# A change to a kernel

A Trainium2 kernel in Tile for eight cores. Each change is traced through the code before it is run; then its result is given, and at the end why.

## The inputs

From the reference program:

~~~python
kernel_name = 'mk_seq_preln_d1_jaxref_r2_cea20f'
~~~

The reference program's inputs, by name, type and shape, before any split over the cores:

~~~text
L0_attn_x: bfloat16 [4, 2048, 512]
L0_attn_ocr_context: bfloat16 [4, 1024, 512]
L0_attn_Wq: bfloat16 [512, 512]
L0_attn_bq: bfloat16 [512]
L0_attn_Wk: bfloat16 [512, 512]
L0_attn_bk: bfloat16 [512]
L0_attn_Wv: bfloat16 [512, 512]
L0_attn_bv: bfloat16 [512]
L0_attn_Wo: bfloat16 [512, 512]
L0_attn_bo: bfloat16 [512]
L0_attn_ocr_bias: bfloat16 [512]
L0_ffn_weight: bfloat16 [512, 512]
L0_ffn_bias: bfloat16 [512]
~~~

## The kernel

This version passes the check below.

~~~python
import math
from collections import deque
from contextlib import ExitStack
import ml_dtypes
import numpy as np
import concourse.bass as bass
from concourse import mybir
BF = mybir.dt.bfloat16
F32 = mybir.dt.float32
I32 = mybir.dt.int32
AF = mybir.ActivationFunctionType
ALU = mybir.AluOpType
AX = mybir.AxisListType
PSUM = bass.MemoryType.PSUM
D = 512
SCALE = 1.0 / math.sqrt(32.0)
BAND = 0.1
EPS = 1e-5
def input_shard_spec():
    return {}
def _band_table():
    m = np.ones((128, 132), np.float32)
    for k in range(128):
        m[k, k:k + 5] = math.exp(BAND)
    return m.astype(ml_dtypes.bfloat16)
def _edge_table():
    t = np.ones((8, 128, 4), np.float32)
    e = math.exp(BAND)
    for r in range(8):
        if r % 2 == 0:
            t[r, 0, 0] = t[r, 0, 1] = t[r, 1, 1] = e
        else:
            t[r, 126, 2] = t[r, 127, 2] = t[r, 127, 3] = e
    return t.reshape(1024, 4).astype(ml_dtypes.bfloat16)
def kernel(tc, ins, outs):
    nc = tc.nc
    out = outs[0][:].flatten_outer_dims()
    xf = ins["L0_attn_x"][:].flatten_outer_dims()
    pid = nc.partition_id()
    other = (pid // 2) * 2048 + (1 - pid % 2) * 1024
    ident_d = nc.inline_tensor(np.eye(128, dtype=ml_dtypes.bfloat16), name="ident_c")
    band_d = nc.inline_tensor(_band_table(), name="band_c")
    edge_d = nc.inline_tensor(_edge_table(), name="edge_c")
    ENG = mybir.EngineType
    with ExitStack() as st:
        cp = st.enter_context(tc.tile_pool(name="const", bufs=1))
        big = st.enter_context(tc.tile_pool(name="big", bufs=1))
        wk = st.enter_context(tc.tile_pool(name="work", bufs=2))
        ep = st.enter_context(tc.tile_pool(name="exp", bufs=4))
        gp = st.enter_context(tc.tile_pool(name="gather", bufs=2))
        sps = st.enter_context(tc.tile_pool(name="sps", bufs=3, space=PSUM))
        ops = st.enter_context(tc.tile_pool(name="ops", bufs=1, space=PSUM))
        mps = st.enter_context(tc.tile_pool(name="mps", bufs=1, space=PSUM))
        xt = {}
        def load_x(t):
            x_t = big.tile([128, D], BF, name=f"x{t}")
            off = pid * 1024 + t * 128 if t < 8 else other + (t - 8) * 128
            nc.sync.dma_start(out=x_t[:], in_=xf[bass.ds(off, 128), :])
            xt[t] = x_t
        wrow = {}
        def load_w(nm, a, eng):
            w = wk.tile([128, D], BF, name="wraw", bufs=14)
            src = ins["L0_ffn_weight" if nm == "f" else f"L0_attn_W{nm}"]
            eng.dma_start(out=w[:], in_=src[a * 128:(a + 1) * 128, :])
            wrow[nm, a] = w
        ident = cp.tile([128, 128], BF, name="ident")
        nc.scalar.dma_start(out=ident[:], in_=ident_d[:, :])
        for nm in "kqv":
            load_w(nm, 0, nc.scalar)
        for t in range(8):
            load_x(t)
        def col(nm, key):
            b = cp.tile([128, 4], BF, name=nm)
            nc.scalar.dma_start(out=b[:], in_=ins[key][:].rearrange("(g p) -> p g", p=128))
            return b
        def rowb(nm, key):
            b = cp.tile([128, D], BF, name=nm)
            nc.sync.dma_start(out=b[:], in_=ins[key][:].partition_broadcast(128))
            return b
        bq = col("bq", "L0_attn_bq")
        ob = col("ob", "L0_attn_ocr_bias")
        bk = col("bk", "L0_attn_bk")
        bv = rowb("bv", "L0_attn_bv")
        band = cp.tile([128, 132], BF, name="band")
        nc.sync.dma_start(out=band[:], in_=band_d[:, :])
        edge = cp.tile([128, 4], BF, name="edge")
        nc.sync.dma_start(out=edge[:], in_=edge_d[bass.ds(pid * 128, 128), :])
        for t in range(8, 16):
            load_x(t)
        bo = rowb("bo", "L0_attn_bo")
        fb = rowb("fb", "L0_ffn_bias")
        for a in range(1, 4):
            for nm in "kqv":
                load_w(nm, a, nc.sync)
        for nm in "of":
            for a in range(4):
                load_w(nm, a, nc.sync)
        ones = cp.tile([128, 32], BF, name="ones")
        nc.vector.memset(ones[:], 1.0)
        mhalf = cp.tile([128, 1], F32, name="mhalf")
        nc.vector.memset(mhalf[:], -0.5)
        bqf = cp.tile([128, 4], F32, name="bqf")
        bkf = cp.tile([128, 4], F32, name="bkf")
        nc.gpsimd.tensor_tensor(bqf[:], bq[:], ob[:], op=ALU.add)
        nc.gpsimd.tensor_copy(bkf[:], bk[:])
        WT = {nm: big.tile([128, 4, D], BF, name=f"WT{nm}") for nm in "kqvof"}
        hT = big.tile([128, 4, 2048], BF, name="hT")
        KT = big.tile([128, 4, 2048], BF, name="KT")
        QT = big.tile([128, 4, 1024], BF, name="QT")
        V = big.tile([128, 16, D], BF, name="V")
        OT = big.tile([128, 4, 1024], BF, name="OT")
        acc = [big.tile([128, 512], F32, name=f"acc{c}") for c in range(4)]
        def misc(shape, dt, pro=False):
            if pro:
                return sps.tile(shape, dt, name="pm", tag="S")
            return mps.tile(shape, dt, name="mm", tag="m")
        def copy(dst, src, eng):
            (nc.scalar.copy if eng == "a" else nc.vector.tensor_copy)(dst, src)
        def transpose4(src, dst, eng="v", pro=False):
            ps = misc([128, 4, 128], BF, pro)
            for i in range(4):
                nc.tensor.transpose(ps[:, i, :], src[:, i * 128:(i + 1) * 128], ident[:])
            copy(dst, ps[:], eng)
        def wt_block(nm, a, eng="v", src=None, pro=False):
            transpose4(wrow[nm, a] if src is None else src, WT[nm][:, :, a * 128:(a + 1) * 128], eng, pro)
        def stats(src, tag, bufs=2):
            s6 = wk.tile([128, 6], F32, name="s6" + tag, bufs=bufs)
            nc.vector.bn_stats(s6[:], src)
            mv = wk.tile([128, 2], F32, name="mv" + tag, bufs=bufs)
            nc.vector.bn_aggr(mv[:], s6[:])
            ve = wk.tile([128, 1], F32, name="ve" + tag, bufs=bufs)
            nc.gpsimd.tensor_scalar(ve[:], mv[:, 1:2], EPS, None, op0=ALU.add)
            rs = wk.tile([128, 1], F32, name="rs" + tag, bufs=bufs)
            nc.gpsimd.tensor_tensor(rs[:], ve[:], mhalf[:], op=ALU.pow)
            return mv, rs
        ln = {}
        def ln_a(t):
            ln[t] = stats(xt[t][:], "a", bufs=4)
        def ln_b(t, eng="v", pro=False):
            mv, rs = ln.pop(t)
            h = wk.tile([128, D], BF, name="h", bufs=3)
            nc.vector.tensor_scalar(h[:], xt[t][:], mv[:, 0:1], rs[:], op0=ALU.subtract, op1=ALU.mult)
            transpose4(h, hT[:, :, t * 128:(t + 1) * 128], eng, pro)
        cur = {}
        def proj_T(nm, g, lo, n, part, pro=False, eng="v"):
            dst, bias = (QT, bqf) if nm == "q" else (KT, bkf)
            if part in (0, None):
                cur[nm] = misc([128, 512], F32, pro)
            ps = cur[nm]
            for i in ((0, 1) if part == 0 else (2, 3) if part == 1 else range(4)):
                nc.tensor.matmul(ps[:, :n], WT[nm][:, i, g * 128:(g + 1) * 128], hT[:, i, lo:lo + n],
                                 start=(i == 0), stop=(i == 3))
            if part != 0:
                if eng == "a":
                    nc.scalar.activation(dst[:, g, lo:lo + n], ps[:, :n], AF.Identity, bias=bias[:, g:g + 1])
                else:
                    nc.vector.tensor_scalar(dst[:, g, lo:lo + n], ps[:, :n], bias[:, g:g + 1], None, op0=ALU.add)
        def proj_V(g, t0, n, part, pro=False):
            if part in (0, None):
                cur["v"] = misc([128, 4, 128], F32, pro)
            ps = cur["v"]
            rng = range(n) if part is None else range(n // 2) if part == 0 else range(n // 2, n)
            for tt in rng:
                for i in range(4):
                    nc.tensor.matmul(ps[:, tt, :], hT[:, i, (t0 + tt) * 128:(t0 + tt + 1) * 128],
                                     WT["v"][:, i, g * 128:(g + 1) * 128], start=(i == 0), stop=(i == 3))
            if part != 0:
                nc.vector.tensor_tensor(V[:, t0:t0 + n, g * 128:(g + 1) * 128], ps[:, :n, :],
                                        bv[:, g * 128:(g + 1) * 128].unsqueeze(1).to_broadcast([128, n, 128]), op=ALU.add)
        Es, Ss = {}, {}
        units = [(c, 0, kp, kp == 0, kp == 3, "A") for c in range(4) for kp in range(4)]
        units += [(c, 0, kp, kp == 4, kp == 7, "B") for c in range(4) for kp in range(4, 8)]
        units += [(c, 1, kp, kp == 0, kp == 7, "") for c in range(4) for kp in range(8)]
        units += [(c, g, kp, kp == 0, kp == 7, "") for c in range(4) for g in (2, 3) for kp in range(8)]
        NU = len(units)
        def qk(u):
            c, g, kp = units[u][:3]
            for hp in range(2):
                S = sps.tile([128, 2, 2, 256], F32, name="S", tag="S")
                Ss[u, hp] = S
            for k in range(2):
                for hh in range(4):
                    nc.tensor.matmul(Ss[u, hh // 2][:, hh % 2, k, :],
                                     KT[32 * hh:32 * hh + 32, g, (2 * kp + k) * 128:(2 * kp + k + 1) * 128],
                                     QT[32 * hh:32 * hh + 32, g, c * 256:(c + 1) * 256], start=True, stop=True)
        def exps(u):
            E = ep.tile([128, 4, 2, 256], BF, name="E")
            Es[u] = E
            for hp in range(2):
                nc.scalar.activation(E[:, hp * 2:hp * 2 + 2], Ss.pop((u, hp))[:], AF.Exp, scale=SCALE)
        def bands(u):
            c, g, kp = units[u][:3]
            E = Es[u]
            for k in range(2):
                kt = 2 * kp + k
                lo, hi = max(kt * 128 - 2, c * 256), min(kt * 128 + 130, c * 256 + 256)
                todo = []
                if kt < 8 and lo < hi:
                    o = lo - (kt * 128 - 2)
                    todo.append((lo - c * 256, hi - c * 256, band[:, o:o + hi - lo]))
                if kt == 8 and c == 3:
                    todo.append((254, 256, edge[:, 0:2]))
                if kt == 15 and c == 0:
                    todo.append((0, 2, edge[:, 2:4]))
                for a, b, m in todo:
                    sl = E[:, :, k, a:b]
                    nc.vector.tensor_tensor(sl, sl, m.unsqueeze(1).to_broadcast([128, 4, b - a]), op=ALU.mult)
        def pv(u):
            c, g, kp, first, last, half = units[u]
            E = Es.pop(u)
            if first:
                cur["o"] = ops.tile([128, 512], F32, name="O")
            O = cur["o"]
            for k in range(2):
                kt = 2 * kp + k
                for hh in range(4):
                    nc.tensor.matmul(O[32 * hh:32 * hh + 32, 0:256], V[:, kt, g * 128 + hh * 32:g * 128 + hh * 32 + 32],
                                     E[:, hh, k, :], start=(first and k == 0), stop=(last and k == 1), skip_group_check=True)
                for hh in range(4):
                    nc.tensor.matmul(O[32 * hh:32 * hh + 32, 256:512], ones[:], E[:, hh, k, :],
                                     start=False, stop=(last and k == 1), skip_group_check=True)
        dq = deque()
        def fin(u):
            c, g, kp, first, last, half = units[u]
            if not last:
                return
            if half == "A":
                nc.vector.tensor_copy(acc[c][:], cur["o"][:])
                return
            if half == "B":
                od = acc[c]
                nc.vector.tensor_tensor(od[:], od[:], cur["o"][:], op=ALU.add)
            else:
                od = wk.tile([128, 512], F32, name="od")
                nc.vector.tensor_copy(od[:], cur["o"][:])
            for q in range(2):
                dq.append(lambda q=q: nc.vector.reciprocal(od[:, 256 + 128 * q:384 + 128 * q], od[:, 256 + 128 * q:384 + 128 * q]))
            dq.append(lambda: nc.vector.tensor_tensor(OT[:, g, c * 256:(c + 1) * 256], od[:, 0:256], od[:, 256:512], op=ALU.mult))
        def quant(src, dst, tag):
            s3 = src.rearrange("p (b k) -> p b k", k=32)
            am = wk.tile([128, 16], F32, name="am" + tag)
            sc = wk.tile([128, 16], F32, name="sc" + tag)
            inv = wk.tile([128, 16], F32, name="inv" + tag)
            y = wk.tile([128, 16, 32], F32, name="y" + tag)
            m = wk.tile([128, 16, 32], F32, name="m" + tag)
            nc.vector.tensor_reduce(am[:], s3, axis=AX.X, op=ALU.max, apply_absolute_value=True)
            nc.vector.tensor_scalar(sc[:], am[:], 1.0 / 7.5, 1e-30, op0=ALU.mult, op1=ALU.max)
            nc.vector.reciprocal(inv[:], sc[:])
            yield
            nc.vector.tensor_tensor(y[:], s3, inv[:].unsqueeze(2).to_broadcast([128, 16, 32]), op=ALU.mult)
            nc.vector.tensor_scalar(m[:].bitcast(I32), y[:].bitcast(I32), 0x7F800000, None, op0=ALU.bitwise_and)
            yield
            nc.vector.tensor_scalar(m[:], m[:], 1.0, 1.5 * 2.0 ** 20, op0=ALU.max, op1=ALU.mult)
            nc.vector.tensor_tensor(y[:], y[:], m[:], op=ALU.add)
            yield
            nc.vector.tensor_tensor(y[:], y[:], m[:], op=ALU.subtract)
            nc.vector.tensor_tensor(dst.rearrange("p (b k) -> p b k", k=32), y[:],
                                    sc[:].unsqueeze(2).to_broadcast([128, 16, 32]), op=ALU.mult)
            yield
        ov = out.rearrange("(r t p) f -> p r t f", r=8, p=128)
        def send(t, mine):
            every = gp.tile([128, 8, D], BF, name="every")
            with tc.collective(replica_groups=[list(range(8))], shared_outs=[every[:]], sems=1) as cc:
                (recv,) = cc.sems
                inc = cc.remote_dma_broadcast_einops(every[:], mine[:], remote_sem=recv, repeat="R p f -> S p R f")
                cc.wait_inc(recv, inc, acquire=[every[:]])
            nc.sync.dma_start(out=ov[:, :, t, :], in_=every[:])
        def ffn(t, pro=False):
            xb = wk.tile([128, D], F32, name="xb")
            nc.gpsimd.tensor_tensor(xb[:], xt[t][:], bo[:], op=ALU.add)
            A = misc([128, 512], F32, pro)
            for g in range(4):
                nc.tensor.matmul(A[:], OT[:, g, t * 128:(t + 1) * 128], WT["o"][:, g, :], start=(g == 0), stop=(g == 3))
                if g == 1:
                    yield 526
            x1 = wk.tile([128, D], F32, name="x1")
            nc.vector.tensor_tensor(x1[:], A[:], xb[:], op=ALU.add)
            mv, rs = stats(x1[:], "f")
            x1b = wk.tile([128, D], F32, name="x1b")
            nc.gpsimd.tensor_tensor(x1b[:], x1[:], fb[:], op=ALU.add)
            yield 526
            h2 = wk.tile([128, D], F32, name="h2")
            nc.vector.tensor_scalar(h2[:], x1[:], mv[:, 0:1], rs[:], op0=ALU.subtract, op1=ALU.mult)
            xd = wk.tile([128, D], BF, name="xd")
            for _ in quant(h2[:], xd[:], "f"):
                yield 0
            xdT = wk.tile([128, 4, 128], BF, name="xdT")
            transpose4(xd, xdT[:], "v", pro)
            yield 264
            F = misc([128, 512], F32, pro)
            for i in range(4):
                nc.tensor.matmul(F[:], xdT[:, i, :], WT["f"][:, i, :], start=(i == 0), stop=(i == 3))
                if i == 1:
                    yield 526
            mine = gp.tile([128, D], BF, name="mine")
            nc.vector.tensor_tensor(mine[:], F[:], x1b[:], op=ALU.add)
            send(t, mine)
            yield 526
        def wf_block(a):
            wd = wk.tile([128, D], BF, name="wd")
            for _ in quant(wrow["f", a][:], wd[:], "f"):
                yield 0
            wt_block("f", a, src=wd)
            yield 264
        def chain(*gens):
            for g_ in gens:
                yield from g_
        def one(fn, cost):
            fn()
            yield cost
        def kv_fill(g, b):
            proj_T("k", g, b * 512, 512, 0)
            yield 526
            proj_T("k", g, b * 512, 512, 1)
            yield 526
            proj_V(g, b * 4, 4, 0)
            yield 528
            proj_V(g, b * 4, 4, 1)
            yield 528
        def q_fill(g, b):
            proj_T("q", g, b * 512, 512, 0)
            yield 526
            proj_T("q", g, b * 512, 512, 1)
            yield 526
        def w_fill(g):
            for nm in "kqv":
                wt_block(nm, g)
                yield 264
        def ln_fill(t0):
            ln_a(t0)
            yield 0
            ln_a(t0 + 1)
            yield 0
            ln_b(t0)
            yield 264
            ln_b(t0 + 1)
            yield 264
        with tc.manual_schedule(engines={ENG.PE, ENG.Activation, ENG.DVE}):
            wt_block("k", 0, "a", pro=True)
            wt_block("q", 0, "a", pro=True)
            for t in range(4):
                ln_a(t)
            for t in range(2):
                ln_b(t, "a" if t % 2 else "v", pro=True)
            wt_block("v", 0, "a", pro=True)
            proj_T("q", 0, 0, 256, None, pro=True, eng="a")
            proj_T("k", 0, 0, 256, None, pro=True)
            qk(0)
            proj_V(0, 0, 2, None)
            fill = []
            def own_rest():
                for t in range(2, 8, 2):
                    ln_b(t)
                    ln_b(t + 1)
                    if t < 6:
                        ln_a(t + 2)
                        ln_a(t + 3)
                    proj_T("k", 0, t * 128, 256, None)
                    proj_V(0, t, 2, None)
                    yield 1000
                    proj_T("q", 0, t * 128, 256, None)
                    yield 526
            fill.append((own_rest(), [0, 1, 1, 2, 2, 11]))
            for t in range(8, 16, 2):
                fill.append((ln_fill(t), 14))
            for b in (2, 3):
                fill.append((kv_fill(0, b), 15 + 2 * (b - 2)))
            for g in (1, 2, 3):
                d = {1: 31, 2: 63, 3: 71}[g]
                fill.append((w_fill(g), d))
                fill.append((q_fill(g, 0), d))
                for b in range(4):
                    fill.append((kv_fill(g, b), d + 2 * b))
                fill.append((q_fill(g, 1), d + 8))
                if g > 1:
                    for a in (2 * g - 4, 2 * g - 3):
                        fill.append((wf_block(a), 80))
            for a in range(4):
                fill.append((one(lambda a=a: wt_block("o", a), 264), 79))
            fq = deque(fill)
            ready = {83: 0, 99: 1, 115: 2}
            def run_fill(u):
                spent = 0
                while fq:
                    gen, dl = fq[0]
                    if isinstance(dl, list):
                        if not dl:
                            fq.popleft()
                            continue
                        if spent >= 500 and dl[0] > u + 1:
                            return
                        spent += max(next(gen), 130)
                        dl.pop(0)
                        continue
                    if spent >= 500 and dl > u + 1:
                        return
                    v = next(gen, None)
                    if v is None:
                        fq.popleft()
                        continue
                    spent += max(v, 260)
            run_fill(-1)
            for u in range(NU):
                exps(u)
                if u in ready:
                    c = ready[u] * 2
                    fq.append((ffn(c), 999))
                    fq.append((ffn(c + 1), 999))
                if u + 1 < NU:
                    qk(u + 1)
                if u > 0:
                    pv(u - 1)
                    fin(u - 1)
                if dq:
                    dq.popleft()()
                bands(u)
                run_fill(u)
            pv(NU - 1)
            fin(NU - 1)
            while fq:
                run_fill(999)
            while dq:
                dq.popleft()()
            ga, gb = ffn(6, True), ffn(7, True)
            alive = [ga, gb]
            while alive:
                for g_ in list(alive):
                    if next(g_, None) is None:
                        alive.remove(g_)
~~~

## The check

Each version is built for the chip and then run in the instruction-level simulator with its race detector on. The run must end, and the outputs must be finite and agree with the reference within bounds. A version can fail by a data race, a semaphore race, a deadlock, NaN or inf, wrong values, a read of memory that it has not written, or a refusal by the build. The simulator fills memory that was never written with NaN and refuses most reads of bytes that still belong to an earlier tile. Tile gives a tile its slot at its first write; tiles of one tag take their slots in the order in which the code first writes them, while other ready work may be reordered; a deadlock over slots is found when the kernel is built.

## Change 1, to the kernel above

~~~diff
--- before.py
+++ after.py
@@ -52,23 +52,17 @@
         ops = st.enter_context(tc.tile_pool(name="ops", bufs=1, space=PSUM))
         mps = st.enter_context(tc.tile_pool(name="mps", bufs=1, space=PSUM))
         xt = {}
-        def load_x(t):
+        def load_x(t, eng):
             x_t = big.tile([128, D], BF, name=f"x{t}")
             off = pid * 1024 + t * 128 if t < 8 else other + (t - 8) * 128
-            nc.sync.dma_start(out=x_t[:], in_=xf[bass.ds(off, 128), :])
+            eng.dma_start(out=x_t[:], in_=xf[bass.ds(off, 128), :])
             xt[t] = x_t
         wrow = {}
         def load_w(nm, a, eng):
-            w = wk.tile([128, D], BF, name="wraw", bufs=14)
+            w = wk.tile([128, D], BF, name="wraw", bufs=7)
             src = ins["L0_ffn_weight" if nm == "f" else f"L0_attn_W{nm}"]
             eng.dma_start(out=w[:], in_=src[a * 128:(a + 1) * 128, :])
             wrow[nm, a] = w
-        ident = cp.tile([128, 128], BF, name="ident")
-        nc.scalar.dma_start(out=ident[:], in_=ident_d[:, :])
-        for nm in "kqv":
-            load_w(nm, 0, nc.scalar)
-        for t in range(8):
-            load_x(t)
         def col(nm, key):
             b = cp.tile([128, 4], BF, name=nm)
             nc.scalar.dma_start(out=b[:], in_=ins[key][:].rearrange("(g p) -> p g", p=128))
@@ -77,39 +71,47 @@
             b = cp.tile([128, D], BF, name=nm)
             nc.sync.dma_start(out=b[:], in_=ins[key][:].partition_broadcast(128))
             return b
-        bq = col("bq", "L0_attn_bq")
-        ob = col("ob", "L0_attn_ocr_bias")
-        bk = col("bk", "L0_attn_bk")
-        bv = rowb("bv", "L0_attn_bv")
-        band = cp.tile([128, 132], BF, name="band")
-        nc.sync.dma_start(out=band[:], in_=band_d[:, :])
-        edge = cp.tile([128, 4], BF, name="edge")
-        nc.sync.dma_start(out=edge[:], in_=edge_d[bass.ds(pid * 128, 128), :])
-        for t in range(8, 16):
-            load_x(t)
-        bo = rowb("bo", "L0_attn_bo")
-        fb = rowb("fb", "L0_ffn_bias")
-        for a in range(1, 4):
-            for nm in "kqv":
-                load_w(nm, a, nc.sync)
-        for nm in "of":
-            for a in range(4):
-                load_w(nm, a, nc.sync)
-        ones = cp.tile([128, 32], BF, name="ones")
-        nc.vector.memset(ones[:], 1.0)
-        mhalf = cp.tile([128, 1], F32, name="mhalf")
-        nc.vector.memset(mhalf[:], -0.5)
-        bqf = cp.tile([128, 4], F32, name="bqf")
-        bkf = cp.tile([128, 4], F32, name="bkf")
-        nc.gpsimd.tensor_tensor(bqf[:], bq[:], ob[:], op=ALU.add)
-        nc.gpsimd.tensor_copy(bkf[:], bk[:])
         WT = {nm: big.tile([128, 4, D], BF, name=f"WT{nm}") for nm in "kqvof"}
         hT = big.tile([128, 4, 2048], BF, name="hT")
         KT = big.tile([128, 4, 2048], BF, name="KT")
         QT = big.tile([128, 4, 1024], BF, name="QT")
         V = big.tile([128, 16, D], BF, name="V")
         OT = big.tile([128, 4, 1024], BF, name="OT")
-        acc = [big.tile([128, 512], F32, name=f"acc{c}") for c in range(4)]
+        acc = [big.tile([128, 512], F32, name=f"acc{c}") for c in range(3)]
+        ident = cp.tile([128, 128], BF, name="ident")
+        band = cp.tile([128, 132], BF, name="band")
+        edge = cp.tile([128, 4], BF, name="edge")
+        load_x(0, nc.sync)
+        load_x(1, nc.sync)
+        nc.scalar.dma_start(out=ident[:], in_=ident_d[:, :])
+        for nm in "kqv":
+            load_w(nm, 0, nc.scalar)
+        bk = col("bk", "L0_attn_bk")
+        bq = col("bq", "L0_attn_bq")
+        ob = col("ob", "L0_attn_ocr_bias")
+        for t in range(2, 4):
+            load_x(t, nc.sync)
+        bv = rowb("bv", "L0_attn_bv")
+        nc.sync.dma_start(out=band[:], in_=band_d[:, :])
+        nc.sync.dma_start(out=edge[:], in_=edge_d[bass.ds(pid * 128, 128), :])
+        for t in range(4, 16):
+            load_x(t, nc.sync)
+        bo = rowb("bo", "L0_attn_bo")
+        fb = rowb("fb", "L0_ffn_bias")
+        for nm in "qkvo":
+            lo = 0 if nm == "o" else 128
+            for i in range(4):
+                nc.sync.dma_start_transpose(out=WT[nm][:, i, lo:], in_=ins[f"L0_attn_W{nm}"][lo:, i * 128:(i + 1) * 128])
+        for a in range(4):
+            load_w("f", a, nc.sync)
+        zero = cp.tile([128, D], BF, name="zero")
+        nc.vector.memset(zero[:], 0.0)
+        ones = cp.tile([128, 32], BF, name="ones")
+        nc.vector.memset(ones[:], 1.0)
+        mhalf = cp.tile([128, 2], F32, name="mhalf")
+        nc.vector.memset(mhalf[:], -0.5)
+        bqf = cp.tile([128, 4], F32, name="bqf")
+        bkf = cp.tile([128, 4], F32, name="bkf")
         def misc(shape, dt, pro=False):
             if pro:
                 return sps.tile(shape, dt, name="pm", tag="S")
@@ -123,56 +125,77 @@
             copy(dst, ps[:], eng)
         def wt_block(nm, a, eng="v", src=None, pro=False):
             transpose4(wrow[nm, a] if src is None else src, WT[nm][:, :, a * 128:(a + 1) * 128], eng, pro)
-        def stats(src, tag, bufs=2):
-            s6 = wk.tile([128, 6], F32, name="s6" + tag, bufs=bufs)
-            nc.vector.bn_stats(s6[:], src)
-            mv = wk.tile([128, 2], F32, name="mv" + tag, bufs=bufs)
-            nc.vector.bn_aggr(mv[:], s6[:])
-            ve = wk.tile([128, 1], F32, name="ve" + tag, bufs=bufs)
-            nc.gpsimd.tensor_scalar(ve[:], mv[:, 1:2], EPS, None, op0=ALU.add)
-            rs = wk.tile([128, 1], F32, name="rs" + tag, bufs=bufs)
-            nc.gpsimd.tensor_tensor(rs[:], ve[:], mhalf[:], op=ALU.pow)
+        def stats(srcs, tag):
+            n = len(srcs)
+            mv = wk.tile([128, n, 2], F32, name="mv" + tag, bufs=3)
+            for j, src in enumerate(srcs):
+                s6 = wk.tile([128, 6], F32, name="s6" + tag, bufs=3)
+                nc.vector.bn_stats(s6[:], src)
+                nc.vector.bn_aggr(mv[:, j, :], s6[:])
+            rs = wk.tile([128, n], F32, name="rs" + tag, bufs=3)
+            nc.gpsimd.scalar_tensor_tensor(rs[:], mv[:, :, 1], EPS, mhalf[:, :n], op0=ALU.add, op1=ALU.pow)
             return mv, rs
-        ln = {}
-        def ln_a(t):
-            ln[t] = stats(xt[t][:], "a", bufs=4)
-        def ln_b(t, eng="v", pro=False):
-            mv, rs = ln.pop(t)
-            h = wk.tile([128, D], BF, name="h", bufs=3)
-            nc.vector.tensor_scalar(h[:], xt[t][:], mv[:, 0:1], rs[:], op0=ALU.subtract, op1=ALU.mult)
-            transpose4(h, hT[:, :, t * 128:(t + 1) * 128], eng, pro)
+        hs = {}
+        def ln(p, eng):
+            mv, rs = stats([xt[2 * p][:], xt[2 * p + 1][:]], "a")
+            h = wk.tile([128, 2, D], BF, name="h", bufs=4)
+            for j in range(2):
+                eng.tensor_scalar(h[:, j, :], xt[2 * p + j][:], mv[:, j, 0:1], rs[:, j:j + 1], op0=ALU.subtract, op1=ALU.mult)
+            hs[p] = h
+        def lnT(p, eng="v"):
+            h = hs.pop(p)
+            ps = misc([128, 4, 256], BF, True)
+            for j in range(2):
+                for i in range(4):
+                    nc.tensor.transpose(ps[:, i, j * 128:(j + 1) * 128], h[:, j, i * 128:(i + 1) * 128], ident[:])
+            copy(hT[:, :, p * 256:(p + 1) * 256], ps[:], eng)
         cur = {}
-        def proj_T(nm, g, lo, n, part, pro=False, eng="v"):
+        def mm4(ps, lhsT, rhs, start, stop):
+            for j in range(4):
+                nc.tensor.matmul(ps[32 * j:32 * j + 32], lhsT[:, 32 * j:32 * j + 32], rhs, start=start, stop=stop,
+                                 skip_group_check=True)
+        def proj_T(nm, g, lo, n, part=None, pro=False, eng="v"):
             dst, bias = (QT, bqf) if nm == "q" else (KT, bkf)
             if part in (0, None):
                 cur[nm] = misc([128, 512], F32, pro)
             ps = cur[nm]
             for i in ((0, 1) if part == 0 else (2, 3) if part == 1 else range(4)):
-                nc.tensor.matmul(ps[:, :n], WT[nm][:, i, g * 128:(g + 1) * 128], hT[:, i, lo:lo + n],
-                                 start=(i == 0), stop=(i == 3))
+                mm4(ps[:, :n], WT[nm][:, i, g * 128:(g + 1) * 128], hT[:, i, lo:lo + n], i == 0, i == 3)
             if part != 0:
                 if eng == "a":
                     nc.scalar.activation(dst[:, g, lo:lo + n], ps[:, :n], AF.Identity, bias=bias[:, g:g + 1])
                 else:
                     nc.vector.tensor_scalar(dst[:, g, lo:lo + n], ps[:, :n], bias[:, g:g + 1], None, op0=ALU.add)
-        def proj_V(g, t0, n, part, pro=False):
+        def proj_V(g, t0, n, part=None, pro=False):
             if part in (0, None):
                 cur["v"] = misc([128, 4, 128], F32, pro)
             ps = cur["v"]
             rng = range(n) if part is None else range(n // 2) if part == 0 else range(n // 2, n)
             for tt in rng:
                 for i in range(4):
-                    nc.tensor.matmul(ps[:, tt, :], hT[:, i, (t0 + tt) * 128:(t0 + tt + 1) * 128],
-                                     WT["v"][:, i, g * 128:(g + 1) * 128], start=(i == 0), stop=(i == 3))
+                    mm4(ps[:, tt, :], hT[:, i, (t0 + tt) * 128:(t0 + tt + 1) * 128],
+                        WT["v"][:, i, g * 128:(g + 1) * 128], i == 0, i == 3)
             if part != 0:
                 nc.vector.tensor_tensor(V[:, t0:t0 + n, g * 128:(g + 1) * 128], ps[:, :n, :],
                                         bv[:, g * 128:(g + 1) * 128].unsqueeze(1).to_broadcast([128, n, 128]), op=ALU.add)
+        units = []
+        def visit(c, g, kps, mode=""):
+            for kp in kps:
+                units.append((c, g, kp, kp == kps[0], kp == kps[-1], mode))
+        visit(0, 0, [0, 1], "A")
+        visit(1, 0, [0, 1, 2], "A")
+        visit(2, 0, [0, 1, 2, 3], "A")
+        visit(3, 0, list(range(8)))
+        visit(0, 0, list(range(2, 8)), "B")
+        visit(1, 0, list(range(3, 8)), "B")
+        visit(2, 0, list(range(4, 8)), "B")
+        done = {}
+        for c, g in [(0, 1), (1, 1), (2, 1), (3, 1), (0, 2), (1, 2), (0, 3), (1, 3), (2, 2), (2, 3), (3, 2), (3, 3)]:
+            visit(c, g, list(range(8)))
+            if g == 3:
+                done[len(units) - 1] = c
+        NU = len(units)
         Es, Ss = {}, {}
-        units = [(c, 0, kp, kp == 0, kp == 3, "A") for c in range(4) for kp in range(4)]
-        units += [(c, 0, kp, kp == 4, kp == 7, "B") for c in range(4) for kp in range(4, 8)]
-        units += [(c, 1, kp, kp == 0, kp == 7, "") for c in range(4) for kp in range(8)]
-        units += [(c, g, kp, kp == 0, kp == 7, "") for c in range(4) for g in (2, 3) for kp in range(8)]
-        NU = len(units)
         def qk(u):
             c, g, kp = units[u][:3]
             for hp in range(2):
@@ -266,164 +289,153 @@
                 cc.wait_inc(recv, inc, acquire=[every[:]])
             nc.sync.dma_start(out=ov[:, :, t, :], in_=every[:])
         def ffn(t, pro=False):
-            xb = wk.tile([128, D], F32, name="xb")
-            nc.gpsimd.tensor_tensor(xb[:], xt[t][:], bo[:], op=ALU.add)
-            A = misc([128, 512], F32, pro)
-            for g in range(4):
-                nc.tensor.matmul(A[:], OT[:, g, t * 128:(t + 1) * 128], WT["o"][:, g, :], start=(g == 0), stop=(g == 3))
-                if g == 1:
-                    yield 526
-            x1 = wk.tile([128, D], F32, name="x1")
-            nc.vector.tensor_tensor(x1[:], A[:], xb[:], op=ALU.add)
-            mv, rs = stats(x1[:], "f")
-            x1b = wk.tile([128, D], F32, name="x1b")
-            nc.gpsimd.tensor_tensor(x1b[:], x1[:], fb[:], op=ALU.add)
-            yield 526
-            h2 = wk.tile([128, D], F32, name="h2")
-            nc.vector.tensor_scalar(h2[:], x1[:], mv[:, 0:1], rs[:], op0=ALU.subtract, op1=ALU.mult)
-            xd = wk.tile([128, D], BF, name="xd")
-            for _ in quant(h2[:], xd[:], "f"):
-                yield 0
-            xdT = wk.tile([128, 4, 128], BF, name="xdT")
-            transpose4(xd, xdT[:], "v", pro)
-            yield 264
-            F = misc([128, 512], F32, pro)
-            for i in range(4):
-                nc.tensor.matmul(F[:], xdT[:, i, :], WT["f"][:, i, :], start=(i == 0), stop=(i == 3))
-                if i == 1:
-                    yield 526
-            mine = gp.tile([128, D], BF, name="mine")
-            nc.vector.tensor_tensor(mine[:], F[:], x1b[:], op=ALU.add)
-            send(t, mine)
-            yield 526
+            s = {}
+            def a0():
+                s["A"] = misc([128, 512], F32, pro)
+                s["xb"] = wk.tile([128, D], F32, name="xb")
+                nc.gpsimd.tensor_tensor(s["xb"][:], xt[t][:], bo[:], op=ALU.add)
+                for g in range(2):
+                    mm4(s["A"], OT[:, g, t * 128:(t + 1) * 128], WT["o"][:, g, :], g == 0, False)
+            def a1():
+                for g in range(2, 4):
+                    mm4(s["A"], OT[:, g, t * 128:(t + 1) * 128], WT["o"][:, g, :], False, g == 3)
+                x1 = wk.tile([128, D], F32, name="x1")
+                nc.vector.tensor_tensor(x1[:], s["A"][:], s["xb"][:], op=ALU.add)
+                s["mv"], s["rs"] = stats([x1[:]], "f")
+                s["x1"] = x1
+            def d0():
+                s["x1b"] = wk.tile([128, D], F32, name="x1b")
+                nc.gpsimd.tensor_tensor(s["x1b"][:], s["x1"][:], fb[:], op=ALU.add)
+                s["h2"] = wk.tile([128, D], F32, name="h2")
+                nc.vector.tensor_scalar(s["h2"][:], s["x1"][:], s["mv"][:, 0, 0:1], s["rs"][:, 0:1], op0=ALU.subtract, op1=ALU.mult)
+                s["xd"] = wk.tile([128, D], BF, name="xd")
+                s["q"] = quant(s["h2"][:], s["xd"][:], "f")
+                next(s["q"])
+            def tr():
+                s["xdT"] = wk.tile([128, 4, 128], BF, name="xdT")
+                transpose4(s["xd"], s["xdT"][:], "v", pro)
+            def f0():
+                s["F"] = misc([128, 512], F32, pro)
+                for i in range(2):
+                    mm4(s["F"], s["xdT"][:, i, :], WT["f"][:, i, :], i == 0, False)
+            def f1():
+                for i in range(2, 4):
+                    mm4(s["F"], s["xdT"][:, i, :], WT["f"][:, i, :], False, i == 3)
+                mine = gp.tile([128, D], BF, name="mine")
+                nc.vector.tensor_tensor(mine[:], s["F"][:], s["x1b"][:], op=ALU.add)
+                send(t, mine)
+            nq = lambda: next(s["q"])
+            return deque([("A", a0), ("B", a1), ("d", d0), ("d", nq), ("d", nq), ("d", nq), ("P", tr), ("A", f0), ("B", f1)])
         def wf_block(a):
-            wd = wk.tile([128, D], BF, name="wd")
-            for _ in quant(wrow["f", a][:], wd[:], "f"):
-                yield 0
-            wt_block("f", a, src=wd)
-            yield 264
-        def chain(*gens):
-            for g_ in gens:
-                yield from g_
-        def one(fn, cost):
-            fn()
-            yield cost
-        def kv_fill(g, b):
-            proj_T("k", g, b * 512, 512, 0)
-            yield 526
-            proj_T("k", g, b * 512, 512, 1)
-            yield 526
-            proj_V(g, b * 4, 4, 0)
-            yield 528
-            proj_V(g, b * 4, 4, 1)
-            yield 528
-        def q_fill(g, b):
-            proj_T("q", g, b * 512, 512, 0)
-            yield 526
-            proj_T("q", g, b * 512, 512, 1)
-            yield 526
-        def w_fill(g):
-            for nm in "kqv":
-                wt_block(nm, g)
-                yield 264
-        def ln_fill(t0):
-            ln_a(t0)
-            yield 0
-            ln_a(t0 + 1)
-            yield 0
-            ln_b(t0)
-            yield 264
-            ln_b(t0 + 1)
-            yield 264
-        with tc.manual_schedule(engines={ENG.PE, ENG.Activation, ENG.DVE}):
+            s = {}
+            def q0():
+                s["wd"] = wk.tile([128, D], BF, name="wd", bufs=4)
+                s["q"] = quant(wrow["f", a][:], s["wd"][:], "f")
+                next(s["q"])
+            nq = lambda: next(s["q"])
+            return [("d", q0), ("d", nq), ("d", nq), ("d", nq)], ("P", lambda: wt_block("f", a, src=s["wd"]))
+        def proj_pieces(g):
+            out_ = []
+            def add(fn, *args):
+                out_.append(("A", lambda: fn(*args, 0)))
+                out_.append(("B", lambda: fn(*args, 1)))
+            add(proj_T, "q", g, 0, 512)
+            for b in range(4):
+                add(proj_T, "k", g, b * 512, 512)
+                add(proj_V, g, b * 4, 4)
+            add(proj_T, "q", g, 512, 512)
+            return out_
+        def kp_(p):
+            proj_T("k", 0, p * 256, 256)
+        def qp_(p):
+            proj_T("q", 0, p * 256, 256)
+        def vp_(p):
+            proj_V(0, 2 * p, 2)
+        def lnp(p):
+            ln(p, nc.gpsimd)
+        early = {
+            0: [(vp_, 1), (qp_, 1), (lnp, 3)], 1: [(lnT, 2), (kp_, 2)], 2: [(qp_, 2)], 3: [(vp_, 2), (lnT, 3), (lnp, 4)],
+            4: [(kp_, 3)], 5: [(qp_, 3)], 6: [(vp_, 3), (lnT, 4), (lnp, 5)], 7: [(kp_, 4)], 8: [(vp_, 4), (lnp, 6)], 9: [(lnT, 5)],
+            10: [(kp_, 5), (lnp, 7)], 11: [(vp_, 5), (lnT, 6)], 12: [(kp_, 6)], 13: [(vp_, 6), (lnT, 7)], 14: [(kp_, 7)], 15: [(vp_, 7)],
+        }
+        with tc.manual_schedule(engines={ENG.PE, ENG.Activation, ENG.DVE, ENG.Pool}):
+            warm = misc([128, 512], F32, True)
+            for _ in range(10):
+                nc.tensor.matmul(warm[:], zero[:, :128], zero[:], start=True, stop=True, skip_group_check=True)
+            ln(0, nc.vector)
+            ln(1, nc.gpsimd)
             wt_block("k", 0, "a", pro=True)
             wt_block("q", 0, "a", pro=True)
-            for t in range(4):
-                ln_a(t)
-            for t in range(2):
-                ln_b(t, "a" if t % 2 else "v", pro=True)
+            nc.gpsimd.tensor_copy(bkf[:], bk[:])
+            nc.gpsimd.tensor_tensor(bqf[:], bq[:], ob[:], op=ALU.add)
+            lnT(0)
             wt_block("v", 0, "a", pro=True)
-            proj_T("q", 0, 0, 256, None, pro=True, eng="a")
-            proj_T("k", 0, 0, 256, None, pro=True)
+            proj_T("k", 0, 0, 256, pro=True, eng="a")
+            proj_T("q", 0, 0, 256)
+            ln(2, nc.gpsimd)
             qk(0)
-            proj_V(0, 0, 2, None)
-            fill = []
-            def own_rest():
-                for t in range(2, 8, 2):
-                    ln_b(t)
-                    ln_b(t + 1)
-                    if t < 6:
-                        ln_a(t + 2)
-                        ln_a(t + 3)
-                    proj_T("k", 0, t * 128, 256, None)
-                    proj_V(0, t, 2, None)
-                    yield 1000
-                    proj_T("q", 0, t * 128, 256, None)
-                    yield 526
-            fill.append((own_rest(), [0, 1, 1, 2, 2, 11]))
-            for t in range(8, 16, 2):
-                fill.append((ln_fill(t), 14))
-            for b in (2, 3):
-                fill.append((kv_fill(0, b), 15 + 2 * (b - 2)))
-            for g in (1, 2, 3):
-                d = {1: 31, 2: 63, 3: 71}[g]
-                fill.append((w_fill(g), d))
-                fill.append((q_fill(g, 0), d))
-                for b in range(4):
-                    fill.append((kv_fill(g, b), d + 2 * b))
-                fill.append((q_fill(g, 1), d + 8))
-                if g > 1:
-                    for a in (2 * g - 4, 2 * g - 3):
-                        fill.append((wf_block(a), 80))
+            lnT(1)
+            proj_V(0, 0, 2)
+            proj_T("k", 0, 256, 256)
+            main = deque(p for g in (1, 2, 3) for p in proj_pieces(g))
+            wfq = deque()
             for a in range(4):
-                fill.append((one(lambda a=a: wt_block("o", a), 264), 79))
-            fq = deque(fill)
-            ready = {83: 0, 99: 1, 115: 2}
-            def run_fill(u):
-                spent = 0
-                while fq:
-                    gen, dl = fq[0]
-                    if isinstance(dl, list):
-                        if not dl:
-                            fq.popleft()
-                            continue
-                        if spent >= 500 and dl[0] > u + 1:
-                            return
-                        spent += max(next(gen), 130)
-                        dl.pop(0)
+                d_, p_ = wf_block(a)
+                wfq.extend(d_)
+                main.append(p_)
+            lists = [main, wfq]
+            lock = None
+            def step(u):
+                nonlocal lock
+                pe = dv = 0
+                for L in list(lists):
+                    if not L:
+                        lists.remove(L)
                         continue
-                    if spent >= 500 and dl > u + 1:
-                        return
-                    v = next(gen, None)
-                    if v is None:
-                        fq.popleft()
+                    if L is wfq and u < 24:
                         continue
-                    spent += max(v, 260)
-            run_fill(-1)
+                    kind, fn = L[0]
+                    if kind == "d":
+                        if dv < 2:
+                            dv += 1
+                            L.popleft()
+                            fn()
+                        continue
+                    if pe or (lock is not None and lock is not L):
+                        continue
+                    pe = 1
+                    L.popleft()
+                    fn()
+                    lock = L if kind == "A" else None
+            start_at = {}
             for u in range(NU):
                 exps(u)
-                if u in ready:
-                    c = ready[u] * 2
-                    fq.append((ffn(c), 999))
-                    fq.append((ffn(c + 1), 999))
                 if u + 1 < NU:
                     qk(u + 1)
                 if u > 0:
                     pv(u - 1)
                     fin(u - 1)
+                    if u - 1 in done:
+                        start_at[u + 3] = done[u - 1]
                 if dq:
                     dq.popleft()()
                 bands(u)
-                run_fill(u)
+                if u in start_at:
+                    c = start_at[u]
+                    lists.append(ffn(2 * c))
+                    lists.append(ffn(2 * c + 1))
+                for fn, p in early.get(u, ()):
+                    fn(p)
+                if u >= 16:
+                    step(u)
             pv(NU - 1)
             fin(NU - 1)
-            while fq:
-                run_fill(999)
+            while lists:
+                step(999)
             while dq:
                 dq.popleft()()
-            ga, gb = ffn(6, True), ffn(7, True)
-            alive = [ga, gb]
-            while alive:
-                for g_ in list(alive):
-                    if next(g_, None) is None:
-                        alive.remove(g_)
+            alive = [ffn(6, True), ffn(7, True)]
+            while any(alive):
+                for L in alive:
+                    if L:
+                        L.popleft()[1]()
~~~

### Trace

**1. Diff inventory.**
- `load_x` takes an engine; `wraw` goes from 14 to 7 bufs; the preamble loads are reordered.
- `acc` goes from 4 to 3 tiles. `WT` for k, q, v (columns 128 on) and all of o is now filled by `nc.sync.dma_start_transpose`.
- New `zero`; `mhalf` is [128,2]; the `bqf`/`bkf` ops move into the schedule.
- `stats` is batched, with a GpSimd `scalar_tensor_tensor`; `ln`/`lnT` work on token pairs; `h` is [128,2,512] with 4 bufs.
- `mm4` splits projection and FFN matmuls into four 32-column pieces.
- The unit order changes (modes A, B, "").
- `ffn` and `wf_block` become lists of pieces; `wd` has 4 bufs; `step` with `lock` replaces `run_fill`; the `early` table is new; Pool joins `manual_schedule`; ten warm matmuls are added.

**2. `wraw`.** Do 7 slots hold every load? The tiles are k0, q0, v0 and f0 to f3, which is seven, so no load waits on a slot. `wt_block` is now called only with a=0 for k, q, v and through `src=wd` for f, so no missing `wrow` key is read.

**3. `WT` bytes.** For k, `wt_block("k", 0, ...)` writes columns 0:128 of all four blocks i. The DMA writes `[:, i, 128:]` from `W[128:, i*128:(i+1)*128]`, [384,128] turned into [128,384]. For o, `lo = 0` covers all 512 columns. For f, four blocks come from `wf_block`. Every byte has a writer, and `WT[p,i,o] = W[o, i*128+p]` matches the old meaning. The dtype is two bytes, the destination is SBUF, the issuer is SP, the row counts 384 and 512 are multiples of 16, and the byte start 256 within a 1024-byte block keeps 32-byte alignment if the tile has it. The Trainium skill's DMA page allows this only from SP or ACT and warns of two transposing streams; only SP transposes here, so there is one stream. Against the later remote broadcasts, Tile serializes transposes with collectives and remote sends.

**4. Space.** Per partition: `wraw` −7 KiB, `acc` −2, `zero` +1, `h` from 3 to 8 KiB is +5, `wd` +2. Net is about −1 KiB. PSUM is unchanged: 3×2 + 1 + 1 = 8 banks. The `lnT` tile [128,4,256] bf16 is 2048 bytes, inside an S slot of 4096.

**5. `stats`.** `mv[:, :, 1]` is [128,n], `mhalf[:, :n]` matches, and the result is (var+EPS)^−0.5. All operands are SBUF, so GpSimd may read them; Pool `pow` was already in use, though the three-operand form is new there. The scalars `mv[:, j, 0:1]` and `rs[:, j:j+1]` are both F32. No page names this form on Pool, so some build risk stays.

**6. `mm4` and accumulate bits.** Could one quarter's `start` wipe another's sum? The pieces write partitions 32j to 32j+31, four different quadrants, and by the Trainium skill's PSUM page a `first_mm` clears only the bank within the quadrants written. In `proj_V`, tt=1 starts after tt=0 has received i=0..3, and clearing bits leaves data. All pieces use K=128, so no different row tiles share a bank here; `qk` keeps one bank per hh. Answered by the quadrant slices.

**7. Units and attention operands.** Counts are 2+3+4+8+6+5+4 = 32, then 12×8, so NU=128. Early dependencies by hand:
- `qk(1)` (c0,kp1) at u=0 needs k1, issued before the loop.
- `qk(2)` (c1) at u=1 needs q1, issued at u=0.
- `qk(4)` (kp2) at u=3: k2 at u=1. `qk(5)` (c2) at u=4: q2 at u=2.
- `qk(8)` (kp3) at u=7: k3 at u=4. `qk(9)` (c3) at u=8: q3 at u=5.
- `qk(13)` to `qk(16)` (kp4 to 7) at u=12 to 15: k4, k5, k6, k7 at u=7, 10, 12, 14.
- `pv(16)` (kp7) at u=17: v7 at u=15.

Each `lnT(p)` follows its `ln(p)`: 3 at u=0 then 3, 4 at 3 then 6, 7 at 10 then 13. No read precedes its write.

**8. Main list.** There are 20 pieces per g, one per u from 16: g=1 at 16–35, g=2 at 36–55, g=3 at 56–75, f blocks at 76–79. Unit 32 is queued at u=31; k block 0 ended at 19. Unit 38 (kp 6) needs k block 3 (31) and v block 3 (33), and `pv(38)` is at u=39. The c=2 query is done at 35 and used at unit 48. Unit 64 needs g=2 and unit 80 needs g=3, both done in time.

The `wfq` takes one piece per u from 24 to 39, so all four `wd` tiles exist before u=76. Four bufs hold them.

**9. The single `mps` slot.** Could two open groups want tag `m`? `lock = L if kind == "A" else None` bars every other PE piece until the matching B, and `early` ends at 15 while `step` begins at 16. No circular wait.

**10. `acc` and O.** A is used for c=0,1,2 only (units 1, 4, 8); c=3 runs all eight kp in mode "". B adds for c=0..2. `fin` copies O on DVE before the next `first` pv reuses the slot.

**11. FFN timing.** `done` = {87:0, 95:1, 111:2, 127:3}, so starts are u=91, 99, 115. `fin(87)` queues three pieces, run at 88, 89, 90, so OT is complete. ffn0 ends at 99 and ffn1 at 102; ffn2 takes its first PE piece at 103, and ffn3 ends at 114. ffn4 starts at 115 and ffn5 ends at 126. At most two FFNs hold bufs=2 tiles such as `x1b` (ffn0 93–99, ffn1 95–102; ffn2 from 105). `quant` has four yields: one `next` in `d0`, three `nq`; the fourth follows the write of `xd`.

`lists.remove(L)` compares by equality, but only empty deques can equal an empty one, so nothing pending is dropped.

**12. S slots.** Order: warm, k, q, lnT0, v, proj k, S(0,0), S(0,1), lnT1, S(1,·). `warm` has no reader and frees after its matmuls. S(1,0) waits on `exps(0)`, which needs only `qk(0)`. At u=1 the `lnT(2)` tile waits for `exps(1)`, already issued. In the tail, ffn6 and ffn7 hold at most two of three slots.

**13. Pool in program order.** `ln(0)` on DVE waits for Pool's `rs`, which waits for earlier DVE `bn_aggr`; no loop. `h` for `ln(4)` needs `lnT(0)`, long issued. Could `send` block Pool for ever? Later Pool work such as ffn2's `xb` may wait behind it, but send(0) depends only on earlier work and all cores run the same order. The collective's inner code is not printed.

**14. Weighing.** No fault was found. The riskiest new accesses are the Pool `scalar_tensor_tensor` and the transposing DMAs. The latter's coverage is closed by `lo = 0 if nm == "o" else 128`; the former's operands are legal SBUF F32. The shared PSUM slot is closed by the `lock` line. The forecast is a pass, with the remaining risk in a build refusal or in Pool order around the collective.

Verdict before the run: it passes the check (chance of passing: 77 in 100).

### Result

The version was refused by the build.

~~~text
ValueError: I-247: Engine Pool is invalid for TensorScalarPtr instruction. Must be DVE. A scalar_tensor_tensor runs only on the Vector engine (DVE), and the compiler refuses the program. Use nc.vector.scalar_tensor_tensor
~~~

## Trying a fix

The build says that engine Pool is invalid for a TensorScalarPtr instruction when that instruction is a scalar_tensor_tensor, which only DVE runs. The change wrote exactly one: `nc.gpsimd.scalar_tensor_tensor(rs[:], mv[:, :, 1], EPS, mhalf[:, :n], op0=ALU.add, op1=ALU.pow)` in `stats`, fused from the earlier Pool `tensor_scalar` add and Pool `tensor_tensor` pow. Step 5 checked its shapes and memory and left the form on Pool as a risk. Both `ln` and `ffn` reach the line through `stats`. The repair has to give (var + EPS)^-0.5 for n columns in allowed instructions. Splitting the fused line into the two Pool operations of the passing kernel, with an [128, n] intermediate, keeps the batching and leaves the power on Pool. Moving it to `nc.vector` would put a `pow` there that no printed version uses.

~~~diff
--- before.py
+++ after.py
@@ -134,5 +134,7 @@
                 nc.vector.bn_aggr(mv[:, j, :], s6[:])
             rs = wk.tile([128, n], F32, name="rs" + tag, bufs=3)
-            nc.gpsimd.scalar_tensor_tensor(rs[:], mv[:, :, 1], EPS, mhalf[:, :n], op0=ALU.add, op1=ALU.pow)
+            ve = wk.tile([128, n], F32, name="ve" + tag, bufs=3)
+            nc.gpsimd.tensor_scalar(ve[:], mv[:, :, 1], EPS, None, op0=ALU.add)
+            nc.gpsimd.tensor_tensor(rs[:], ve[:], mhalf[:, :n], op=ALU.pow)
             return mv, rs
         hs = {}
~~~

Both operations ran on Pool in the passing kernel, so the refused form is gone. The `ve` tiles take six small slots, as many as before the change, and each is read by the next Pool instruction, so no slot cycle arises. The refusal may have hidden others: the Pool `tensor_scalar` in `ln` takes two pointer scalars, the transposing DMAs are new, and Pool is now scheduled manually around the sends. A pass is more likely than not. Chance of passing: 72 in 100.

The patched version passed the check.

The run confirms that the split form builds and that the refusal hid no second fault the check sees; the patched version was not run on a chip. The patch cures the fault for the check. It gives up the fusion, at the cost of one more Pool operation and the `ve` tiles, and keeps the batching over n columns. The message's own way, `nc.vector.scalar_tensor_tensor`, was not run.

## Why change 1 failed

The pairing of operation and engine decides the case, and the rule comes from the build's message: a `scalar_tensor_tensor` runs on the Vector engine alone. No schedule, shape or value enters. The `eng` argument in `ln(0, nc.vector)` moves only the normalization, so it would not have helped. Before the change, the add and the power were separate Pool operations joined by `ve`, which protected these lines.

On a chip. The build refuses this version, so no program exists and nothing reaches a chip.

The trace in hindsight. Step 5 went wrong. It had the right line, and even said "the three-operand form is new there", but rested on "All operands are SBUF, so GpSimd may read them" and left the form itself as "some build risk". Its checks test memory and shape, not whether Pool has the operation. Evidence that Pool ran `pow` in a `tensor_tensor` was carried over to a different instruction. Step 14 repeats the slip with "legal SBUF F32" and leaves the form as a remaining risk of a build refusal, though it names it among the riskiest accesses.

The diff showed the signal: the removed lines spelled the computation as two Pool operations, and the added line was the failing version's only `scalar_tensor_tensor`, so no passing line vouched for it on Pool. The rule itself had to be known; no line of the kernel or the diff states it.

Recounted, the space change of step 4, the unit numbers of steps 7 and 8, and the `done` and FFN times of step 11 hold. The patched version's pass fits this: the step 14 worries over the transposing DMAs and Pool's order around the collective did not come true in the check.

To carry over. When a change writes a `scalar_tensor_tensor`, whether new or fused from two operations, check that the engine supports that operation before its operands: the build accepts it on the Vector engine only, though Pool took `tensor_scalar` and `tensor_tensor` with the same `add` and `pow`.
